# A change to a kernel

A Trainium2 kernel in raw Bass. Each change is traced through the code before it is run; then its result is given, and at the end why.

## The inputs

From the reference program:

~~~python
kernel_name = 'mk_perceiver_d2_seqx_r4_f1c90a'
~~~

The reference program's inputs, by name, type and shape:

~~~text
x: float32 [8, 64, 512]
ctx_1024: float32 [8, 1601, 256]
mask_BxS2_bf1: bool [8, 1601]
L0_xattn_Wq: float32 [512, 512]
L0_xattn_bq: float32 [512]
L0_xattn_Wk: float32 [256, 512]
L0_xattn_bk: float32 [512]
L0_xattn_Wv: float32 [256, 512]
L0_xattn_bv: float32 [512]
L0_xattn_Wkv_dca: float32 [256, 1024]
L0_xattn_bkv_dca: float32 [1024]
L0_xattn_qn_w: float32 [32]
L0_xattn_qn_b: float32 [32]
L0_xattn_kn_w: float32 [32]
L0_xattn_kn_b: float32 [32]
L0_xattn_kn_dca_w: float32 [32]
L0_xattn_kn_dca_b: float32 [32]
L0_xattn_Wo: float32 [512, 512]
L0_xattn_bo: float32 [512]
L0_attn_W_Q: float32 [16, 128, 512]
L0_attn_W_K: float32 [16, 128, 512]
L0_attn_W_V: float32 [16, 128, 512]
L0_attn_W_O: float32 [16, 512, 128]
L0_ffn_gate_w: float32 [8, 512]
L0_ffn_w_up: float32 [1408, 512]
L0_ffn_w_gate: float32 [1408, 512]
L0_ffn_w_down: float32 [512, 1408]
L0_ffn_up_A: float32 [8, 16, 512]
L0_ffn_up_B: float32 [8, 1408, 16]
L0_ffn_gate_A: float32 [8, 16, 512]
L0_ffn_gate_B: float32 [8, 1408, 16]
L0_ffn_down_A: float32 [8, 16, 1408]
L0_ffn_down_B: float32 [8, 512, 16]
L1_xattn_Wq: float32 [512, 2048]
L1_xattn_Wk: float32 [256, 1024]
L1_xattn_Wv: float32 [256, 1024]
L1_xattn_Wo: float32 [2048, 512]
L1_attn_w_qkv: float32 [2560, 512]
L1_attn_w_o: float32 [512, 2048]
L1_ffn_w_up: float32 [1024, 512]
L1_ffn_w_down: float32 [512, 1024]
~~~

## The kernel

This version passes the check below. Parts that the changes do not touch are left out, as marked.

~~~python
from contextlib import ExitStack
import numpy as np
import concourse.bass as bass
import concourse.mybir as mybir
F32 = mybir.dt.float32
F32R = mybir.dt.float32r
BF16 = mybir.dt.bfloat16
U8 = mybir.dt.uint8
U32 = mybir.dt.uint32
ALU = mybir.AluOpType
ACT = mybir.ActivationFunctionType
AX = mybir.AxisListType
P = 128
B, S, D = 8, 64, 512
# ... lines 15 to 17 left out
CC = DKV // P
BANK = 512
FULL = KEYS // P
# ... lines 21 to 24 left out
class Stage:
# ... lines 26 to 36 left out
    def sem(self, name):
        Stage.held.append(self.nc.alloc_semaphore(f"{self.name}_{name}"))
# ... lines 39 to 42 left out
        self.full, self.free = st.sem(f"full{index}"), st.sem(f"free{index}")
# ... lines 44 to 51 left out
class Schedule:
    def __init__(self, steps):
        self.steps, self.part, self.place, self.counts = steps, None, {}, {}
    def begin(self, part):
        self.part = part
# ... lines 57 to 60 left out
    def find(self, part, step, name):
        bank, n = self.place[part, name]
        if part != "prologue":
            n = n + self.counts.get(("prologue", bank), 0) + self.counts.get(("body", bank), 0) * step
# ... lines 65 to 145 left out
class SmallSoftmax:
    def __init__(self, st, scale, mask, groups=T):
# ... lines 148 to 154 left out
        self.max_done = st.sem("max_done")
        self.shifted = st.sem("shifted")
        self.exp_done = st.sem("exp_done")
        self.sum_done = st.sem("sum_done")
        self.inverse_done = st.sem("inverse_done")
        self.probs_ready = st.sem("probs_ready")
        self.probs_flipped = st.sem("probs_flipped")
    def vector_before_exp(self, v, bank, par, n):
# ... lines 163 to 167 left out
        v.tensor_reduce(self.rowmax[:, par, :], L[:, :, :], AX.X, ALU.max).then_inc(self.max_done, 1)
        v.wait_ge(self.max_done, n + 1)
        v.tensor_tensor(L[:, :, :], L[:, :, :], spread(self.rowmax[:, par, :], P), ALU.subtract
                        ).then_inc(self.shifted, 1)
    def scalar_exp(self, act, par, n):
        act.wait_ge(self.shifted, n + 1)
        act.wait_ge(self.probs_flipped, n + 1)
        act.activation(self.probs[par][:, :, :], self.logits[par][:, :, :], ACT.Exp, scale=self.scale
                       ).then_inc(self.exp_done, 1)
    def vector_after_exp(self, v, par, n):
        R = self.probs[par]
        v.wait_ge(self.exp_done, n + 1)
# ... lines 180 to 183 left out
        v.tensor_tensor(R[:, :, :], R[:, :, :], spread(self.rowsum[:, par, :], P), ALU.mult
                        ).then_inc(self.probs_ready, 1)
# ... lines 186 to 190 left out
KT = FULL + 1
QK_EPS = 1e-6
SCALE0 = HD0 ** -0.5
def cross_attention_0(nc, c, d):
    with Stage(nc, "x0") as st:
        ps = st.psum()
        qT = st.sb("qT", [P, HG0, B * S])
# ... lines 198 to 200 left out
        ctxT = st.sb("ctxT", [P, HG0, B * S])
        x0_queries_and_side_keys(nc, c, d, st, ps, qT, wkv, bk, kn, ctxT)
        x0_main_attention(nc, c, d, st, ps, qT, wkv, bk, kn, ctxT)
        x0_output(nc, c, d, st, ps, ctxT)
def x0_queries_and_side_keys(nc, c, d, outer, ps, qT, wkv, bk, kn, ctxT):
    with Stage(nc, "x0a") as st:
# ... lines 207 to 251 left out
        with nc.Block() as block:
            @block.sync
            def _(sp):
                def load(sem, lst, dst, src):
                    sp.dma_start(dst, src).then_inc(sem, 16)
                    lst.append(1)
# ... lines 258 to 268 left out
                N_W.append(1)
# ... lines 270 to 273 left out
            def _(g):
                for j in range(4):
                    rows = slice(32 * j, 32 * j + 32)
                    for tile, w, bias in ((qn, d["L0_xattn_qn_w"], d["L0_xattn_qn_b"]), (kn, d["L0_xattn_kn_w"], d["L0_xattn_kn_b"]),
                                          (sn, d["L0_xattn_kn_dca_w"], d["L0_xattn_kn_dca_b"])):
                        for i, a in enumerate((w, bias)):
                            g.dma_start(tile[rows, i:i + 1], a.rearrange("(p a) -> p a", a=1)).then_inc(loaded_m, 16)
                    for s, a in enumerate((d["L0_xattn_bk"], d["L0_xattn_bv"])):
                        g.dma_start(vbias[rows, 0, 2 * s:2 * s + 2],
# ... lines 283 to 343 left out
            def _(pe):
# ... lines 345 to 383 left out
                def scores(h):
                    rows = slice(32 * (h % 4), 32 * (h % 4) + 32)
                    pe.wait_ge(sm.masked, h + 1)
                    for t in range(T):
                        mm = pe.matmul(ps[:, 4 + h % 2, t * P:(t + 1) * P], qT[rows, h // 4, t * P:(t + 1) * P],
                                       kside[rows, h // 4, :], start=True, stop=True)
                    mm.then_inc(sm.scores_ready, 1)
                def flip(h):
                    pe.wait_ge(sm.probs_ready, h + 1)
# ... lines 393 to 397 left out
                def values(h):
                    rows = slice(32 * (h % 4), 32 * (h % 4) + 32)
# ... lines 400 to 402 left out
                    pe.matmul(ps[rows, 6 + h % 2, :], vside[:, 32 * h:32 * h + 32], probsT[h % 2][:, :],
# ... lines 404 to 415 left out
            def _(act):
# ... lines 417 to 421 left out
                for i in range(T + 1):
                    act.wait_ge(flipped, i + 1)
                    dst, wb = (qT[:, :, i * P:(i + 1) * P], qn) if i < T else (kside[:, :, :], sn)
# ... lines 425 to 434 left out
                def evacuate(h):
                    rows = slice(32 * (h % 4), 32 * (h % 4) + 32)
                    act.wait_ge(o_ready, h + 1)
                    act.activation(ctxT[rows, h // 4, :], ps[rows, 6 + h % 2, :], ACT.Identity,
                                   bias=vbias[rows, 2, h // 4:h // 4 + 1]).then_inc(o_done, 1)
# ... lines 440 to 449 left out
def x0_main_attention(nc, c, d, outer, ps, qT, wkv, bk, kn, ctxT):
    with Stage(nc, "x0b") as st:
        y = st.sb("y", [P, KT, DKV])
# ... lines 453 to 456 left out
        kvar = st.sb("kvar", [P, KT, 8])
        kT = st.sb("kT", [P, HG0, MAIN0])
        vn = st.sb("vn", [P, 2, KT, 8 * HD0])
        qbd = st.sb("qbd", [P, HG0, P])
        rows_sb = [[st.sb(f"rows{g}{u}", [P, MAIN0]) for u in range(2)] for g in range(2)]
# ... lines 462 to 465 left out
        pT = st.sb("pT", [P, KT, 2 * P])
        size = lambda kt: P if kt < FULL else TAIL0
        cols = lambda kt: slice(kt * P, kt * P + size(kt))
        pieces = [(k, 4 * j, 4) for k in range(CC) for j in range(3)] + [(None, FULL, 1)]
        quads = [(0, 4), (4, 4), (8, 4), (FULL, 1)]
        SCALE_LAG, LAG = 4, 5
# ... lines 472 to 495 stand in the diff
                    sched.add(name, 4 + flip % 2)
                    flip += 1
                if op == "K" and k < KT:
                    sched.add(("kv", half, k), kv_bank(half, k))
# ... lines 500 to 504 left out
        full = [st.sem(f"full{i}") for i in range(8)]
        free = [st.sem(f"free{i}") for i in range(8)]
        v_free = st.sem("v_free")
# ... lines 508 to 512 left out
            bank, n = sched.find(part, b, name)
            eng.wait_ge(full[bank], n + 1)
            return ps[:, bank, :], free[bank]
# ... lines 516 to 523 stand in the diff
        kT_done, vn_done = st.sem("kT_done"), st.sem("vn_done")
        yT_hi, yT_done = st.sem("yT_hi"), st.sem("yT_done")
        q_placed = st.sem("q_placed")
        max_done, neg_done = st.sem("max_done"), st.sem("neg_done")
# ... lines 528 to 535 stand in the diff
                body("body", b)
            body("last", B - 1)
        with nc.Block() as block:
            @block.sync
            def _(sp):
                def load(row):
                    sp.dma_start(y[:, 0:FULL, :], row[0:FULL * P].rearrange("(t p) n -> p t n", p=P)
                                 ).then_inc(y_loaded, 16)
                    sp.dma_start(y[0:TAIL0, FULL, :], row[FULL * P:MAIN0]).then_inc(y_loaded, 16)
                load(d["ctx_1024"][0])
                with sp.Fori(0, B - 1) as b:
                    sp.wait_ge(yT_done, len(pieces) * b + len(pieces))
                    sp.sem_inc(apart, 1)
                    load(d["ctx_1024"][bass.ds(b + 1, 1)].rearrange("a k n -> (a k) n"))
            @block.tensor
# ... lines 551 to 562 stand in the diff
                                    mm = pe.transpose(out[:, ch * TAIL0:(ch + 1) * TAIL0],
                                                      y[0:TAIL0, FULL, ch * P:(ch + 1) * P], c.ident[0:TAIL0, 0:TAIL0])
                            else:
                                for t in range(n):
                                    mm = pe.transpose(out[:, t * P:(t + 1) * P], y[:, t0 + t, ch * P:(ch + 1) * P],
                                                      c.ident[:, :])
# ... lines 569 to 578 stand in the diff
                                             start=(ch == 0), stop=(ch == CC - 1))
                            mm.then_inc(done, 1)
# ... lines 581 to 587 stand in the diff
                                                  kx[kt % 2][0:size(kt), 4 * m:4 * m + 4, :].rearrange("p h d -> p (h d)"),
                                                  c.ident[0:size(kt), 0:size(kt)])
# ... lines 590 to 597 stand in the diff
                                rows = slice(64 * u, 64 * u + 64)
                                out, done = wait_free(pe, part, b, ("s", g, i))
                                pe.matmul(out[:, 0:n], qbd[rows, g, :], kT[rows, g, BANK * j:BANK * j + n],
                                          start=True, stop=True).then_inc(done, 1)
                        if op == "F":
                            t0, n = quads[k]
# ... lines 604 to 610 stand in the diff
                                                      rows_sb[g % 2][u][:, cols(t0 + t)], c.ident[:, :])
                                mm.then_inc(done, 1)
                        if op == "V":
                            t0, n = quads[k]
                            for u in range(2):
                                wait_copied(pe, part, b, ("p", g, k, u))
# ... lines 617 to 623 stand in the diff
                            if k == 3:
                                mm.then_inc(full[7], 1)
                steps(pe, body)
# ... lines 627 to 635 stand in the diff
                                             ).then_inc(krstd, 1)
                            g_.wait_ge(krstd, 2 * m + 1)
                            g_.tensor_tensor(kvar[0:n, k, :], kvar[0:n, k, :], c.minus_half[0:n, 0:8], ALU.pow
                                             ).then_inc(krstd, 1)
                steps(g_, body)
            @block.vector
            def _(v):
                v.memset(qbd[:, :, :], 0.0).then_inc(zeroed, 1)
                v.wait_ge(zeroed, 1)
# ... lines 645 to 660 stand in the diff
                            else:
                                hi, lo = (a[:, ch, t0 * P:(t0 + n) * P] for a in yT)
                            split(v, hi, lo, src).then_inc(done, 1)
                            v.sem_inc(apart, 1)
                            wait_copied(v, part, b, ("y", k))
                            v.sem_inc(yT_done, 1)
                        if op == "K":
# ... lines 668 to 689 stand in the diff
                            for i in range(k, k + 2):
                                u, j = i % 2, i // 2
                                n = min(BANK, MAIN0 - BANK * j)
# ... lines 693 to 695 left out
                                                accum_out=chunkmax[:, g % 2, u, j:j + 1]).then_inc(done, 1)
                        if op == "E" and k == 0:
# ... lines 698 to 717 stand in the diff
                        if op == "O":
# ... lines 719 to 732 stand in the diff
                            if ch is None:
                                src = src[:, 0:CC * TAIL0].rearrange("p (k n) -> p k n", k=CC)
                                dst = yT[0][:, :, FULL * P:MAIN0]
                            else:
                                dst = yT[0][:, ch, t0 * P:(t0 + n) * P]
# ... lines 738 to 744 stand in the diff
                                act.activation(sq[k % 2][0:n], kb[k % KB][0:n], ACT.Square).then_inc(sq_done, 1)
                                act.activation(vn[0:n, half, k, :], ps[0:n, kv_bank(half, k), 8 * HD0:16 * HD0], ACT.Copy
                                               ).then_inc(v_free, 1)
                                act.wait_ge(v_free, m + 3)
                                act.sem_inc(vn_done, 1)
                            if k >= LAG:
                                kt = k - LAG
                                src, done = wait_full(act, part, b, ("k", half, kt))
                                act.sem_inc(kx_flipped, 1)
                                src = src[:, 0:2 * P].rearrange("p (g n) -> p g n", g=2)[:, :, 0:size(kt)]
                                act.activation(kT[:, 2 * half:2 * half + 2, cols(kt)], src, ACT.Identity,
                                               scale=kn[:, 0:1], bias=kn[:, 1:2]).then_inc(done, 1)
# ... lines 757 to 763 stand in the diff
                        if op == "F":
# ... lines 765 to 771 stand in the diff
                steps(act, body)
def x0_output(nc, c, d, outer, ps, ctxT):
    with Stage(nc, "x0c") as st:
# ... lines 775 to 777 left out
        with nc.Block() as block:
# ... lines 779 to 784 left out
            def _(pe):
                pe.wait_ge(loaded, 32)
                for t in range(T):
                    for g in range(HG0):
                        mm = pe.matmul(ps[:, t, :], ctxT[:, g, t * P:(t + 1) * P], wo[:, g, :],
# ... lines 790 to 801 left out
def self_attention_0(nc, c, d):
    with Stage(nc, "a0") as st:
# ... lines 804 to 807 left out
        qT = [st.sb(f"qT{u}", [P, B * S]) for u in range(2)]
# ... lines 809 to 823 left out
        with nc.Block() as block:
            @block.sync
            def _(sp):
                sp.dma_start(causal[:, :], c.tables["causal"]).then_inc(mask_loaded, 16)
                def load(u, h):
                    for k, w in enumerate(sources):
# ... lines 830 to 832 left out
                for u in range(2):
                    load(u, slice(u, u + 1))
                with sp.Fori(0, HA // 2 - 1) as i:
                    for u in range(2):
                        flips[1].wait_full(sp, i, 1 + 2 * u)
                        load(u, bass.ds(2 * i + u + 2, 1))
# ... lines 839 to 842 left out
            def _(pe):
# ... lines 844 to 847 left out
                with pe.Fori(0, HA // 2) as i:
# ... lines 849 to 872 left out
                    def scores(u):
# ... lines 874 to 877 left out
                        for t in range(T):
                            mm = pe.matmul(score_banks[u][:, t * P:(t + 1) * P], qT[u][:, t * P:(t + 1) * P],
                                           kT[u][:, t * P:(t + 1) * P], start=True, stop=True)
                        mm.then_inc(sm.scores_ready, 1)
                    def flip_probs(u):
                        f = 8 + u
                        out = flips[f % 2].wait_free(pe, i, f // 2)
                        pe.wait_ge(sm.probs_ready, 2 * i + u + 1)
# ... lines 886 to 914 left out
            def _(act):
# ... lines 916 to 918 left out
                with act.Fori(0, HA // 2) as i:
                    def weights(u):
                        for k in range(4):
# ... lines 922 to 925 left out
                            else:
                                dst = woT[:, bass.ds(2 * i + u, 1), :].rearrange("p a n -> p (a n)")
# ... lines 928 to 933 left out
            def _(v):
# ... lines 935 to 938 left out
                with v.Fori(0, HA // 2) as i:
# ... lines 940 to 942 left out
                    for u in range(2):
                        for k, dst in enumerate((qT[u], kT[u], vn[u])):
# ... lines 945 to 948 left out
                    for u in range(2):
# ... lines 950 to 952 left out
                        copy_ring(6 + u, zT[:, bass.ds(2 * i + u, 1), :].rearrange("p a n -> p (a n)"))
# ... lines 954 to 1104 left out
def ffn_hidden(nc, c, d, ps, cb, mk, a0, ad, bdT):
    with Stage(nc, "fh") as st:
# ... lines 1107 to 1130 left out
        with nc.Block() as block:
            @block.sync
            def _(sp):
                with sp.Fori(0, HT) as i:
                    flips[0].wait_free(sp, i, 0)
                    flips[1].wait_free(sp, i, 0)
                    rows = bass.ds(i * P, P)
                    for k, w in enumerate((d["L0_ffn_w_up"], d["L0_ffn_w_gate"])):
                        sp.dma_start(wn[k][:, :], w[rows, :]).then_inc(loaded, 16)
                    sp.dma_start(wdn[:, :, :], d["L0_ffn_w_down"][:, rows].rearrange("(t p) h -> p t h", p=P)).then_inc(loaded, 16)
                    sp.dma_start(adn[:, :], d["L0_ffn_down_A"][:, :, rows].rearrange("e r h -> (e r) h")).then_inc(loaded, 16)
                    for k, w in enumerate((d["L0_ffn_up_B"], d["L0_ffn_gate_B"])):
                        sp.dma_start(bn[k][:, :].rearrange("p (e r) -> p e r", e=E),
                                     w[:, rows, :].rearrange("e p r -> p e r")).then_inc(loaded, 16)
            @block.tensor
            def _(pe):
# ... lines 1147 to 1149 left out
                with pe.Fori(0, HT) as i:
                    pe.wait_ge(loaded, 96 * i + 96)
                    for f in range(4):
# ... lines 1153 to 1155 left out
                        elif f == 2:
# ... lines 1157 to 1159 left out
                        for j, src in enumerate(srcs):
                            mm = pe.transpose(out[:, j * P:(j + 1) * P], src, c.ident[:, :])
                        mm.then_inc(flips[f % 2].full, 1)
                    for k, (bank, ready) in enumerate(((U, u_ready), (G, g_ready))):
# ... lines 1164 to 1172 left out
                    for k, (bank, ready, read) in enumerate(((U, u_ready, silu_done), (G, g_ready, prod_done))):
# ... lines 1174 to 1183 left out
                for t in range(T):
# ... lines 1185 to 1187 left out
                    cols = slice(t * P, (t + 1) * P)
# ... lines 1189 to 1192 left out
            def _(act):
# ... lines 1194 to 1196 left out
                with act.Fori(0, HT) as i:
                    for f in range(4):
# ... lines 1199 to 1201 left out
                        elif f == 2:
# ... lines 1203 to 1205 left out
                        else:
                            ins = act.activation(wdT[:, bass.ds(i, 1), :].rearrange("p a n -> p (a n)"), src, ACT.Copy)
# ... lines 1208 to 1213 left out
            def _(v):
                v.memset(zeros[:, :], 0.0).then_inc(zeroed, 1)
                v.sem_inc(prod_done, 2)
                with v.Fori(0, HT) as i:
# ... lines 1218 to 1224 left out
                    v.tensor_tensor(mixed[:, bass.ds(i, 1), :].rearrange("p a n -> p (a n)"), ch[0][:, :], ch[1][:, :],
# ... lines 1226 to 1246 left out
def x1_queries(nc, c, d, ps):
    with Stage(nc, "x1a") as st:
# ... lines 1249 to 1252 left out
        qT = [st.sb(f"qT{i}", [P, B * S]) for i in range(2)]
# ... lines 1254 to 1259 left out
        with nc.Block() as block:
# ... lines 1261 to 1273 left out
            def _(pe):
# ... lines 1275 to 1287 left out
                for h in range(H1 + 1):
# ... lines 1289 to 1294 left out
                    if h >= 1:
                        g = h - 1
                        q_banks[g % 2].wait_copied(pe, 0, g // 2)
                        for k in range(CC):
                            out = qy_banks[k].wait_free(pe, 0, g)
                            pe.matmul(out, wkT[:, g // 2, k * P:(k + 1) * P], qT[g % 2][:, :], start=True, stop=True
                                      ).then_inc(qy_banks[k].full, 1)
            @block.scalar
            def _(act):
# ... lines 1304 to 1310 left out
                for h in range(H1):
# ... lines 1312 to 1314 left out
                    act.activation(qT[h % 2][:, :], src, ACT.Copy).then_inc(q_banks[h % 2].free, 1)
# ... lines 1316 to 1323 left out
def x1_attention(nc, c, d, ps, zT):
    with Stage(nc, "x1b") as st:
        y = st.sb("y", [P, KT, DKV])
        yv = st.sb("yv", [P, KT, DKV])
# ... lines 1328 to 1332 left out
        rows_sb = [st.sb(f"rows{u}", [P, KEYS]) for u in range(4)]
# ... lines 1334 to 1338 left out
        pT = [st.sb(f"pT{g}", [P, KT, 2 * P]) for g in range(2)]
        py = [st.sb(f"py{g}", [P, CC, 2 * P]) for g in range(2)]
        GROUPS = PAIRS1 // 2
        size = lambda kt: P if kt < FULL else TAIL1
        cols = lambda kt: slice(kt * P, kt * P + size(kt))
        quads = [(0, 4), (4, 4), (8, 4), (FULL, 1)]
        pieces = [(k, 4 * j, 4) for k in range(CC) for j in range(3)] + [(None, FULL, 1)]
        Y_FLIPS, FLIPS = 8, 8 + 32 + GROUPS
        y_loaded, yv_done = st.sem("y_loaded"), st.sem("yv_done")
# ... lines 1348 to 1352 left out
        max_done, neg_done = st.sem("max_done"), st.sem("neg_done")
        exp_done, inv_done, probs_ready = st.sem("exp_done"), st.sem("inv_done"), st.sem("probs_ready")
# ... lines 1355 to 1367 left out
        with nc.Block() as block:
            @block.sync
            def _(sp):
                sp.dma_start(wv[:, :, :], d["L1_xattn_Wv"].rearrange("(c p) n -> p c n", p=P)).then_inc(wv_loaded, 16)
                with sp.Fori(0, B) as b:
                    sp.wait_ge(yv_done, 2 * b + 2)
                    sp.sem_inc(apart, 1)
                    row = d["ctx_1024"][bass.ds(b, 1)].rearrange("a k n -> (a k) n")
                    sp.dma_start(y[:, 0:FULL, :], row[0:FULL * P].rearrange("(t p) n -> p t n", p=P)
                                 ).then_inc(y_loaded, 16)
                    sp.dma_start(y[0:TAIL1, FULL, :], row[FULL * P:KEYS]).then_inc(y_loaded, 16)
                    sp.wait_ge(mask_done, b + 1)
                    sp.sem_inc(apart, 1)
                    sp.dma_start(mask8[:, :], d["mask_BxS2_bf1"][bass.ds(b, 1), :].partition_broadcast(P)
# ... lines 1382 to 1384 left out
                    sp.dma_start(qy[:, :, :], c.qy_dram[bass.ds(b, 1)].rearrange("a p (c n) -> p (a c) n", c=CC)
                                 ).then_inc(qy_loaded, 16)
            @block.tensor
            def _(pe):
# ... lines 1389 to 1391 left out
                with pe.Fori(0, B) as b:
# ... lines 1393 to 1397 left out
                    pe.wait_ge(y_loaded, 32 * b + 32)
                    for f, (k, t0, n) in enumerate(pieces):
# ... lines 1400 to 1422 left out
                    def flip_probs(g, q):
                        t0, n = quads[q]
                        for u in range(2):
                            out, full = flip_slot(("p", g, q, u))
                            if q == 0:
                                pe.wait_ge(probs_ready, PAIRS1 * b + 2 * g + u + 1)
                                pe.sem_inc(apart, 1)
                            for t in range(n):
                                mm = pe.transpose(out[0:size(t0 + t), t * P:(t + 1) * P],
                                                  rows_sb[(2 * g + u) % 4][:, cols(t0 + t)], c.ident[:, :])
                            mm.then_inc(full, 1)
                    def outputs(g, k, q):
# ... lines 1435 to 1442 left out
                        for t in range(t0, t0 + n):
                            mm = pe.matmul(outs[g % 2].at[:, k * 2 * P:(k + 1) * 2 * P],
                                           yv[0:size(t), t, k * P:(k + 1) * P], pT[g % 2][0:size(t), t, :],
                                           start=(t == 0), stop=(t == KT - 1))
# ... lines 1447 to 1474 left out
            def _(g_):
                g_.sem_inc(yv_done, 2)
                with g_.Fori(0, B) as b:
                    g_.wait_ge(y_loaded, 32 * b + 32)
# ... lines 1479 to 1486 left out
            def _(v):
# ... lines 1488 to 1490 left out
                with v.Fori(0, B) as b:
# ... lines 1492 to 1494 left out
                    def copy_scores(p):
# ... lines 1496 to 1506 left out
                        v.tensor_reduce(rowmax[:, w:w + 1], chunkmax[:, w, :], AX.X, ALU.max).then_inc(max_done, 1)
                        v.wait_ge(max_done, PAIRS1 * b + p + 1)
                        v.tensor_scalar(negmax[:, w:w + 1], rowmax[:, w:w + 1], -SCALE1, None, ALU.mult
                                        ).then_inc(neg_done, 1)
                    def normalise(p):
                        w = p % 4
                        v.wait_ge(exp_done, PAIRS1 * b + p + 1)
                        v.reciprocal(inverse[:, w:w + 1], rowsum[:, w:w + 1]).then_inc(inv_done, 1)
                        v.wait_ge(inv_done, 2 * PAIRS1 * b + 2 * p + 1)
                        v.scalar_tensor_tensor(inverse[:, w:w + 1], rowmax[:, w:w + 1], -0.5 * BIG,
                                               inverse[:, w:w + 1], ALU.is_gt, ALU.mult).then_inc(inv_done, 1)
                        v.wait_ge(inv_done, 2 * PAIRS1 * b + 2 * p + 2)
                        v.tensor_scalar(rows_sb[w][:, :], rows_sb[w][:, :], inverse[:, w:w + 1], None, ALU.mult
                                        ).then_inc(probs_ready, 1)
                    def copy_flips(g):
                        for q, (t0, n) in enumerate(quads):
# ... lines 1523 to 1526 left out
                            m = size(t0)
# ... lines 1528 to 1543 left out
            def _(act):
                for bank in (*flips, *outs):
                    act.sem_inc(bank.free, 1)
                with act.Fori(0, B) as b:
# ... lines 1548 to 1550 left out
                    for f, (k, t0, n) in enumerate(pieces):
# ... lines 1552 to 1560 left out
                    def exps(p):
                        w = p % 4
                        act.wait_ge(neg_done, PAIRS1 * b + p + 1)
                        act.activation(rows_sb[w][:, :], rows_sb[w][:, :], ACT.Exp, scale=SCALE1,
                                       bias=negmax[:, w:w + 1], accum_out=rowsum[:, w:w + 1]).then_inc(exp_done, 1)
                    def copy_flips(g):
                        for q, (t0, n) in enumerate(quads):
# ... lines 1568 to 1570 left out
                            m = size(t0)
# ... lines 1572 to 1576 left out
                    for g in range(GROUPS):
# ... lines 1578 to 1585 left out
                        act.activation(zT[:, 4 * g:4 * g + 4, bass.ds(b * S, S)],
# ... lines 1587 to 1608 left out
HR, KVR, HDR = 32, 4, 64
PAIRSR = HR // KVR // 2
def self_attention_1(nc, c, d):
    with Stage(nc, "a1") as st:
# ... lines 1613 to 1622 left out
        part = [st.sb(f"part{i}", [P, B * S]) for i in range(2)]
        qT = [st.sb(f"qT{i}", [P, B * S]) for i in range(2)]
# ... lines 1625 to 1642 left out
        with nc.Block() as block:
            @block.sync
            def _(sp):
                for dst, src in ((causal, c.tables["causal"]), (cosine, c.tables["cosine"]), (sine, c.tables["sine"]), (turn, c.tables["turn"])):
                    sp.dma_start(dst[:, :], src).then_inc(tables_loaded, 16)
                with sp.Fori(0, KVR) as g:
# ... lines 1649 to 1652 left out
                    sp.dma_start(wqn[:, :, :], w[bass.ds(g * 2 * PAIRSR * HDR, 2 * PAIRSR * HDR), :]
                                 .rearrange("(j p) n -> p j n", p=P)).then_inc(w_loaded, 16)
                    for k in range(2):
                        sp.dma_start(wkvn[k][:, :], w[bass.ds(g * HDR + (HR + KVR * k) * HDR, HDR), :]
                                     ).then_inc(w_loaded, 16)
                    sp.dma_start(won[:, :, :], d["L1_attn_w_o"][:, bass.ds(g * PAIRSR * P, PAIRSR * P)]
# ... lines 1659 to 1663 left out
            def _(pe):
# ... lines 1665 to 1669 left out
                with pe.Fori(0, KVR) as g:
# ... lines 1671 to 1712 left out
                    def scores(m):
# ... lines 1714 to 1716 left out
                        for t in range(T):
                            for u in range(2):
                                rows = slice(HDR * u, HDR * u + HDR)
                                mm = pe.matmul(score_banks[u][:, t * P:(t + 1) * P], qT[m % 2][rows, t * P:(t + 1) * P],
                                               kT[rows, t * P:(t + 1) * P], start=True, stop=True)
                                if t == T - 1:
                                    mm.then_inc(sm.scores_ready, 1)
                    def values(m):
                        for u in range(2):
                            f = W_FLIPS + 2 * m + u
                            out = flip_slot(f)
                            pe.wait_ge(sm.probs_ready, 2 * PAIRSR * g + 2 * m + u + 1)
# ... lines 1729 to 1761 left out
            def _(act):
# ... lines 1763 to 1765 left out
                with act.Fori(0, KVR) as g:
# ... lines 1767 to 1776 left out
                    for m in range(PAIRSR):
                        src = flips[m % 2].wait_full(act, g, (2 + PAIRSR + m) // 2)
                        act.activation(woT[:, bass.ds(g * PAIRSR + m, 1), :].rearrange("p a n -> p (a n)"), src, ACT.Copy
# ... lines 1780 to 1793 left out
            def _(v):
# ... lines 1795 to 1800 left out
                with v.Fori(0, KVR) as g:
# ... lines 1802 to 1811 left out
                    def finish(m):
# ... lines 1813 to 1819 left out
                        v.tensor_copy(zT[:, bass.ds(g * PAIRSR + m, 1), :].rearrange("p a n -> p (a n)"), src
# ... lines 1821 to 1824 left out
                    for m in range(PAIRSR):
                        rotate((1 + m) % 2, 1 + m, qT[m % 2])
# ... lines 1827 to 1838 left out
def ternary_ffn(nc, c, d):
    with Stage(nc, "tf") as st:
# ... lines 1841 to 1850 left out
        half = st.sb("half", [P, 2, 2])
# ... lines 1852 to 1867 left out
        W, XQ, Y = ps[:, 2:4, :], ps[:, 4:6, :], ps[:, 6:8, :]
        with nc.Block() as block:
# ... lines 1870 to 1880 left out
            def _(pe):
# ... lines 1882 to 1898 left out
                for n in range(2 * T):
# ... lines 1900 to 1920 left out
                    for o in range(1 if down else 2):
                        for j in range(chunks):
                            rhs = wT[1][:, j, :] if down else wT[0][:, j, o * BANK:(o + 1) * BANK]
                            mm = pe.matmul(Y[:, o, :], xqT[:, j, :], rhs, start=(j == 0), stop=(j == chunks - 1))
# ... lines 1925 to 1948 left out
            def _(v):
# ... lines 1950 to 1958 left out
                v.tensor_scalar(half[:, 0, :], wscale[:, :], 0.5, None, ALU.mult)
                vec(v, v.tensor_scalar(half[:, 1, :], wscale[:, :], -0.5, None, ALU.mult))
# ... lines 1961 to 2061 left out
~~~

## The check

Each version is built for the chip and then run in the instruction-level simulator with its race detector on. The run must end, and the outputs must be finite and agree with the reference within bounds. A version can fail by a data race, a semaphore race, a deadlock, NaN or inf, wrong values, a read of memory that it has not written, or a refusal by the build. The simulator fills memory that was never written with NaN and refuses most reads of bytes that still belong to an earlier tile. The race detector takes semaphore waits and drains, with what follows from them, as order. Queue order serves between TensorE's matmuls and transposes, except in the row-tile case below; on another engine it does not order a compute instruction's write after an earlier compute instruction's read, whatever the distance. It also counts as data races, when nothing orders them, two engines on one PSUM bank and 32-partition quadrant, reads included; two matmuls from different row tiles of one tiling mode into one bank and quadrant; and two Pool instructions in which different Q7 cores both read or both write the same 16 partitions, the cores being counted from each operand's start partition. A wait on an engine's compute instruction covers its earlier compute instructions. Most reads of SBUF or PSUM bytes last written under another tensor's name are refused, padding included.

## Change 1, to the kernel above

~~~diff
--- before.py
+++ after.py
@@ -472,24 +472,40 @@
         KB = 5
         def window(text):
             return [(w[0], int(w[1:])) for w in text.split()]
-        FIRST = window("S0 S2 K0 S4 K1 S6 E0 K2 E1 K3 N0 K4 N1 K5 F0 K6 F1 V0 F2 V1 F3 V2 V3 O0")
-        SECOND = window("S0 S2 K7 S4 K8 S6 E0 K9 E1 K10 N0 K11 N1 K12 F0 K13 F1 K14 V0 F2 K15 V1 F3 K16 K17 V2 V3 O0")
-        SECOND_Y = window("S0 S2 K7 S4 K8 S6 E0 K9 E1 K10 N0 K11 N1 K12 F0 K13 Y0 F1 K14 Y1 V0 F2 K15 Y2 V1 Y3 F3 "
-                          "K16 Y4 K17 V2 Y5 V3 Y6 O0")
-        def plan(part):
+        EVEN = window("F0 K13 F1 K14 V0 F2 K15 V1 F3 K16 V2 K17 V3 O0 Q0 S0 S2 S4 S6 E0 K0 E1 K1 K2 N0 K3 N1 K4 K5 K6")
+        EVEN_Y = window("F0 K13 Y0 F1 K14 V0 Y1 F2 K15 Y2 V1 F3 K16 Y3 V2 K17 Y4 V3 O0 Y5 S0 Y6 S2 S4 S6 E0 K0 E1 K1 K2 "
+                        "N0 K3 N1 K4 K5 K6")
+        ODD = window("S0 S2 F0 S4 F1 S6 E0 V0 F2 V1 E1 F3 V2 K7 V3 O0 N0 K8 K9 N1 K10 K11 K12")
+        LAST = window("F0 F1 V0 F2 V1 F3 V2 V3 O0")
+        def pieces_of(g, seq, text):
+            out = []
+            for op, k in text:
+                if op == "Y" or op == "K" and (g == 3 or g == 2 and k < KT):
+                    out.append((seq + 1, 0, None, op, k))
+                elif op == "K":
+                    out.append((seq, 0 if g == 0 and k >= KT else 1, None, op, k))
+                elif op in "FVO":
+                    out.append((seq if g else seq - 1, None, (g - 1) % 4, op, k))
+                elif op != "Q" or g == 0:
+                    out.append((seq, None, g, op, k))
+            return out
+        def plan(part, b):
             if part == "prologue":
-                return [(0, None, op, k) for op, k in [("Y", f) for f in range(len(pieces))]
-                        + [("K", s) for s in range(KT + LAG)]]
-            ahead = part == "body"
-            windows = [(1, FIRST), (1, SECOND_Y if ahead else SECOND), (0, FIRST), (0, SECOND)]
-            return [(half, g, op, k) for g, (half, w) in enumerate(windows) for op, k in w
-                    if op != "K" or half or ahead]
+                return ([(0, 0, None, "Y", f) for f in range(len(pieces))]
+                        + [(0, 0, None, "K", k) for k in range(KT + LAG)]
+                        + [e for e in pieces_of(0, 0, EVEN) if e[3] not in "FVO" and (e[3] != "K" or e[4] < KT)])
+            if part == "body":
+                return (pieces_of(1, b, ODD) + pieces_of(2, b, EVEN_Y) + pieces_of(3, b, ODD)
+                        + pieces_of(0, b + 1, EVEN))
+            no_next = lambda es: [e for e in es if e[3] != "K" or e[1] == 1]
+            return (pieces_of(1, b, ODD) + no_next(pieces_of(2, b, EVEN)) + no_next(pieces_of(3, b, ODD))
+                    + pieces_of(0, b + 1, LAST))
         kv_bank = lambda half, k: (3, 6)[(k + half) % 2]
         sched = Schedule(B - 1)
         for part in ("prologue", "body", "last"):
             sched.begin(part)
             flip = 0
-            for half, g, op, k in plan(part):
+            for _seq, half, g, op, k in plan(part, 0):
                 names = {"Y": [("y", k)], "F": [("p", g, k, u) for u in range(2)],
                          "K": [("k", half, k - LAG)] if op == "K" and k >= LAG else []}.get(op, [])
                 for name in names:
@@ -516,8 +532,8 @@
         def wait_copied(eng, part, b, name):
             bank, n = sched.find(part, b, name)
             eng.wait_ge(free[bank], n + 2)
-        def tile_no(part, b, half, s):
-            return s if part == "prologue" else KT + 2 * KT * b + (KT if half == 0 else 0) + s
+        def tile_no(seq, half, k):
+            return 2 * KT * seq + (KT * half + k)
         y_loaded = st.sem("y_loaded")
         kb_done, sq_done, kss_done = st.sem("kb_done"), st.sem("sq_done"), st.sem("kss_done")
         krstd, kx_done, kx_flipped = st.sem("krstd"), st.sem("kx_done"), st.sem("kx_flipped")
@@ -528,8 +544,6 @@
         exp_done, inv_done, probs_ready = st.sem("exp_done"), st.sem("inv_done"), st.sem("probs_ready")
         zeroed = st.sem("zeroed")
         apart = st.sem("apart")
-        def y_no(part, b):
-            return 0 if part == "prologue" else b + 1
         def steps(eng, body):
             body("prologue", 0)
             with eng.Fori(0, B - 1) as b:
@@ -551,12 +565,12 @@
             def _(pe):
                 pe.wait_ge(zeroed, 1)
                 def body(part, b):
-                    for half, g, op, k in plan(part):
+                    for seq, half, g, op, k in plan(part, b):
                         if op == "Y":
                             ch, t0, n = pieces[k]
                             out, done = wait_free(pe, part, b, ("y", k))
                             if k == 0:
-                                pe.wait_ge(y_loaded, 32 * y_no(part, b) + 32)
+                                pe.wait_ge(y_loaded, 32 * seq + 32)
                             pe.sem_inc(apart, 1)
                             if ch is None:
                                 for ch in range(CC):
@@ -569,10 +583,9 @@
                             mm.then_inc(done, 1)
                         if op == "K" and k < KT:
                             if k == 0:
-                                pe.wait_ge(yT_done, len(pieces) * (y_no(part, b) + (half == 0 or 0)) if part == "prologue"
-                                           else len(pieces) * (b + 1 + (half == 0)))
+                                pe.wait_ge(yT_done, len(pieces) * seq + len(pieces))
                             out, done = wait_free(pe, part, b, ("kv", half, k))
-                            pe.wait_ge(v_free, tile_no(part, b, half, k) + 1)
+                            pe.wait_ge(v_free, tile_no(seq, half, k) + 1)
                             for ch in range(CC):
                                 mm = matmul3(pe, out[0:size(k), :], [a[:, ch, cols(k)] for a in yT],
                                              [a[:, ch, half].rearrange("p t n -> p (t n)") for a in wkv],
@@ -581,7 +594,7 @@
                         if op == "K" and k >= LAG:
                             kt = k - LAG
                             out, done = wait_free(pe, part, b, ("k", half, kt))
-                            pe.wait_ge(kx_done, tile_no(part, b, half, kt) + 1)
+                            pe.wait_ge(kx_done, tile_no(seq, half, kt) + 1)
                             pe.sem_inc(apart, 1)
                             for m in range(2):
                                 mm = pe.transpose(out[:, m * P:m * P + size(kt)],
@@ -590,8 +603,8 @@
                             mm.then_inc(done, 1)
                         if op == "S":
                             if k == 0 and g % 2 == 0:
-                                pe.wait_ge(kT_done, KT + 2 * KT * b + (KT if g else 0))
-                                pe.wait_ge(q_placed, 4 * b + 4)
+                                pe.wait_ge(kT_done, 2 * KT * seq + (2 * KT if g else KT))
+                                pe.wait_ge(q_placed, 4 * seq + 4)
                             for i in range(k, k + 2):
                                 u, j = i % 2, i // 2
                                 n = min(BANK, MAIN0 - BANK * j)
@@ -604,7 +617,7 @@
                             for u in range(2):
                                 out, done = wait_free(pe, part, b, ("p", g, k, u))
                                 if k == 0:
-                                    pe.wait_ge(probs_ready, 8 * b + 2 * g + u + 1)
+                                    pe.wait_ge(probs_ready, 8 * seq + 2 * g + u + 1)
                                 pe.sem_inc(apart, 1)
                                 for t in range(n):
                                     mm = pe.transpose(out[0:size(t0 + t), t * P:(t + 1) * P],
@@ -617,7 +630,7 @@
                             if k == 0:
                                 wait_free(pe, part, b, ("o", g))
                                 if g % 2 == 0:
-                                    pe.wait_ge(vn_done, KT + 2 * KT * b + (KT if g else 0))
+                                    pe.wait_ge(vn_done, 2 * KT * seq + (2 * KT if g else KT))
                             for t in range(t0, t0 + n):
                                 mm = pe.matmul(ps[:, 7, 0:2 * P], vn[0:size(t), g // 2, t, (g % 2) * P:(g % 2 + 1) * P],
                                                pT[0:size(t), t, :], start=(t == 0), stop=(t == KT - 1))
@@ -627,9 +640,9 @@
             @block.gpsimd
             def _(g_):
                 def body(part, b):
-                    for half, g, op, k in plan(part):
+                    for seq, half, g, op, k in plan(part, b):
                         if op == "K" and k < KT:
-                            n, m = size(k), tile_no(part, b, half, k)
+                            n, m = size(k), tile_no(seq, half, k)
                             g_.wait_ge(kss_done, m + 1)
                             g_.sem_inc(apart, 1)
                             g_.tensor_scalar(kvar[0:n, k, :], kvar[0:n, k, :], 1.0 / HD0, QK_EPS, ALU.mult, ALU.add
@@ -645,16 +658,11 @@
                 for sem in (*free, v_free, v_free):
                     v.sem_inc(sem, 1)
                 def body(part, b):
-                    if part != "prologue":
-                        for j in range(4):
-                            rows = slice(32 * j, 32 * j + 32)
-                            v.tensor_copy(qbd[rows, :, 64 * (j % 2):64 * (j % 2) + 64],
-                                          qT[rows, :, bass.ds(b * S, S)]).then_inc(q_placed, 1)
-                    for half, g, op, k in plan(part):
+                    for seq, half, g, op, k in plan(part, b):
                         if op == "Y":
                             ch, t0, n = pieces[k]
                             src, done = wait_full(v, part, b, ("y", k))
-                            v.wait_ge(yT_hi, len(pieces) * y_no(part, b) + k + 1)
+                            v.wait_ge(yT_hi, len(pieces) * seq + k + 1)
                             if ch is None:
                                 src = src[:, 0:CC * TAIL0].rearrange("p (k n) -> p k n", k=CC)
                                 hi, lo = (a[:, :, FULL * P:MAIN0] for a in yT)
@@ -668,22 +676,22 @@
                             if k < KT:
                                 n = size(k)
                                 src, done = wait_full(v, part, b, ("kv", half, k))
-                                if k >= KB or part != "prologue":
+                                if k >= KB or part != "prologue" or half:
                                     v.sem_inc(apart, 1)
-                                    v.wait_ge(kx_done, tile_no(part, b, half, k - KB + 1 if k >= KB else 0))
+                                    v.wait_ge(kx_done, tile_no(seq, half, k - KB + 1 if k >= KB else 0))
                                 v.tensor_tensor(kb[k % KB][0:n], src[0:n, 0:8 * HD0].rearrange("p (h d) -> p h d", h=8),
                                                 bk[0:n, 8 * half:8 * half + 8], ALU.add).then_inc(done, 1)
                             if 1 <= k <= KT:
                                 kt = k - 1
                                 n = size(kt)
-                                v.wait_ge(sq_done, tile_no(part, b, half, kt) + 1)
+                                v.wait_ge(sq_done, tile_no(seq, half, kt) + 1)
                                 v.tensor_reduce(kvar[0:n, kt, :], sq[kt % 2][0:n], AX.X, ALU.add).then_inc(kss_done, 1)
                             if SCALE_LAG <= k < KT + SCALE_LAG:
                                 kt = k - SCALE_LAG
                                 n = size(kt)
-                                v.wait_ge(krstd, 2 * tile_no(part, b, half, kt) + 2)
+                                v.wait_ge(krstd, 2 * tile_no(seq, half, kt) + 2)
                                 if kt >= 2:
-                                    v.wait_ge(kx_flipped, tile_no(part, b, half, kt) - 1)
+                                    v.wait_ge(kx_flipped, tile_no(seq, half, kt) - 1)
                                 v.tensor_tensor(kx[kt % 2][0:n], kb[kt % KB][0:n], spread(kvar[0:n, kt, :], HD0), ALU.mult
                                                 ).then_inc(kx_done, 1)
                         if op == "S":
@@ -698,20 +706,25 @@
                             for i in range(4, 8):
                                 wait_copied(v, part, b, ("s", g, i))
                             v.tensor_reduce(negmax[:, g % 2, :], chunkmax[:, g % 2, :, :], AX.X, ALU.max).then_inc(max_done, 1)
-                            v.wait_ge(max_done, 4 * b + g + 1)
+                            v.wait_ge(max_done, 4 * seq + g + 1)
                             v.tensor_scalar(negmax[:, g % 2, :], negmax[:, g % 2, :], -SCALE0, None, ALU.mult
                                             ).then_inc(neg_done, 1)
+                        if op == "Q":
+                            for j in range(4):
+                                rows = slice(32 * j, 32 * j + 32)
+                                v.tensor_copy(qbd[rows, :, 64 * (j % 2):64 * (j % 2) + 64],
+                                              qT[rows, :, bass.ds(seq * S, S)]).then_inc(q_placed, 1)
                         if op == "N":
-                            v.wait_ge(exp_done, 8 * b + 2 * g + k + 1)
+                            v.wait_ge(exp_done, 8 * seq + 2 * g + k + 1)
                             v.reciprocal(inverse[:, g % 2, k:k + 1], rowsum[:, g % 2, k:k + 1]).then_inc(inv_done, 1)
-                            v.wait_ge(inv_done, 8 * b + 2 * g + k + 1)
+                            v.wait_ge(inv_done, 8 * seq + 2 * g + k + 1)
                             v.tensor_scalar(rows_sb[g % 2][k][:, :], rows_sb[g % 2][k][:, :],
                                             inverse[:, g % 2, k:k + 1], None, ALU.mult).then_inc(probs_ready, 1)
                         if op == "F":
                             t0, n = quads[k]
                             src, done = wait_full(v, part, b, ("p", g, k, 1))
                             if k == 0:
-                                v.wait_ge(full[7], 4 * b + g)
+                                v.wait_ge(full[7], 4 * seq + g)
                             m = size(t0)
                             v.tensor_copy(pT[0:m, t0:t0 + n, P:2 * P], src[0:m, 0:n * P].rearrange("p (t n) -> p t n", t=n)
                                           ).then_inc(done, 1)
@@ -719,14 +732,14 @@
                             src, done = wait_full(v, part, b, ("o", g))
                             for j in range(4):
                                 rows = slice(32 * j, 32 * j + 32)
-                                o = ctxT[rows, g, bass.ds(b * S, S)]
+                                o = ctxT[rows, g, bass.ds(seq * S, S)]
                                 ins = v.tensor_tensor(o, src[rows, 64 * j:64 * j + 64], o, ALU.add)
                             ins.then_inc(done, 1)
                 steps(v, body)
             @block.scalar
             def _(act):
                 def body(part, b):
-                    for half, g, op, k in plan(part):
+                    for seq, half, g, op, k in plan(part, b):
                         if op == "Y":
                             ch, t0, n = pieces[k]
                             src, _done = wait_full(act, part, b, ("y", k))
@@ -738,7 +751,7 @@
                             act.activation(dst, src, ACT.Copy).then_inc(yT_hi, 1)
                         if op == "K":
                             if k < KT:
-                                n, m = size(k), tile_no(part, b, half, k)
+                                n, m = size(k), tile_no(seq, half, k)
                                 wait_copied(act, part, b, ("kv", half, k))
                                 if k >= 2:
                                     act.wait_ge(kss_done, m - 1)
@@ -757,7 +770,7 @@
                                 wait_copied(act, part, b, ("k", half, kt))
                                 act.sem_inc(kT_done, 1)
                         if op == "E":
-                            act.wait_ge(neg_done, 4 * b + g + 1)
+                            act.wait_ge(neg_done, 4 * seq + g + 1)
                             act.activation(rows_sb[g % 2][k][:, :], rows_sb[g % 2][k][:, :], ACT.Exp,
                                            scale=SCALE0, bias=negmax[:, g % 2, k:k + 1],
                                            accum_out=rowsum[:, g % 2, k:k + 1]).then_inc(exp_done, 1)
@@ -765,7 +778,7 @@
                             t0, n = quads[k]
                             src, done = wait_full(act, part, b, ("p", g, k, 0))
                             if k == 0:
-                                act.wait_ge(full[7], 4 * b + g)
+                                act.wait_ge(full[7], 4 * seq + g)
                             m = size(t0)
                             act.activation(pT[0:m, t0:t0 + n, 0:P], src[0:m, 0:n * P].rearrange("p (t n) -> p t n", t=n),
                                            ACT.Copy).then_inc(done, 1)
~~~

### Trace

Step 1, the hunks in order.
- Window strings, `pieces_of` and `plan(part, b)`: F, V, O of a group move into the next group's window. Entries become `(seq, half, g, op, k)`, and the schedule loop unpacks five.
- `tile_no(seq, half, k)` replaces the old form, and `y_no` goes.
- PE: waits on `y_loaded`, `yT_done`, `v_free`, `kx_done`, `kT_done`, `q_placed`, `probs_ready`, `vn_done` count by `seq`.
- Pool: `tile_no` only.
- Vector: the `qbd` copy moves from the top of the body to op Q; `max_done`, `exp_done`, `inv_done`, `full[7]` and the `ctxT` index go by `seq`.
- Scalar: `yT_hi` side, `neg_done`, `full[7]`, `tile_no`.

Step 2, the plan by hand. `quads` gives FULL = 12, so KT = 13; LAG = 5 gives K0..K17. The old windows end at Y6, so there are 7 pieces and CC = 2.
- Prologue: Y0..Y6, K0..K17 of half 0 seq 0, then Q0 S0..S6 E0 K0 E1 K1 K2 N0 K3 N1 K4 K5 K6 with half 1, seq 0.
- Body b: window 1 has K7..K12 (half 1, b) and F/V/O of group 0. Window 2 has K13..K17 (half 1, b), Y (b+1), K0..K6 (half 0, b+1) and group 1's outputs. Window 3 has K7..K12 (half 0, b+1) and group 2's outputs. Window 0 of b+1 has K13..K17 (half 0, b+1), K0..K6 (half 1, b+1) and group 3 of seq (b+1)-1 = b.
- Last, b = 7: window 2 keeps only K13..K17 of half 1, window 3 loses its K, and `LAST` yields group 3 of seq 7.

Every tile and every group occurs once, in ascending order. Q under g = 2 in EVEN is dropped by `elif op != "Q" or g == 0`.

Step 3, names in the schedule. Is any `(part, name)` placed twice or looked up in the wrong part? In body, ("kv",1,k) has k 7..12 in windows 1 and 0..6 in window 0; ("kv",0,k) covers 0..12 once. ("p",g,..) appears for g = 0,1,2,3 in windows 1,2,3,0. Each lookup (S with E, F with V, V with O) lies in its own window, hence its own part. `find` still gets the loop's `b`, not `seq`. The lines that add "s" and "o" are left out, but the header still binds `g`, `op`, `k`. No clash appears.

Step 4, tile counts. `2 * KT * seq + (KT * half + k)`: half 0 seq 0 gives 0..12, half 1 gives 13..25, seq 1 half 0 gives 26..38. This equals the issue order. `v_free` starts at 2, and tile m waits for m+1, so tile m-2 has been copied. Bank for half 0 k=12 is 3, for half 1 k=0 is 6, for half 1 k=12 is 6, for the next half 0 k=0 is 3: m-2 is always the same bank. Vector at half 1 K0 in the prologue waits `kx_done >= 13`; the scale of tile 12 ran at K16. The added `or half` is what brings that wait in.

Step 5, Y counts. Body b's Y has seq b+1: PE waits `y_loaded` 32(b+2), and the sync loop has issued loads 0..b+1 by then, since it waits `yT_done` 7b+7. `yT_hi` waits 7(b+1)+k+1. K0 of half 0, seq b+1, waits 7(b+1)+7; prologue plus bodies 0..b make exactly that, and Y6 precedes K0. At b = 6 the load is row 7. Could Y0 overwrite `yT` under K12 of half 1? K12 is in window 1, and Scalar waits for PE's later transposes, which complete in order per the Trainium skill's TensorE page.

Step 6, the moved `qbd` copy. Could Vector write `qbd` while group 3's scores still read it? Before Q, Vector waited for scores of group 3 through `wait_copied` on its own copies at E0. Those copies follow full scores. PE then waits `q_placed` 4*seq+4: seq 0 needs 4, one Q done; seq 7 needs 32, eight done (Q in prologue and seven bodies). The new scores' read of `qbd` after the copy is closed by `pe.wait_ge(q_placed, 4 * seq + 4)`.

Step 7, `kT` and `vn`. S of group 0 waits `kT_done` 26*seq+13; K17 stands before Q0 S0 in EVEN. S of group 2 waits 26*seq+26; K17 of half 1 stands before S0 in EVEN_Y. Half 0's `kT` is next written at K5 of window 2, and group 1's scores were in window 1.

The sharp case is `vn`: group 1's V is now in window 2, the same window whose K0..K6 rewrite `vn` half 0. V3 precedes K0 in the string; Scalar writes only after `wait_copied(act, part, b, ("kv", half, k))`, behind Vector's copy of K0's matmul, which PE issued after V3. The same holds for group 3's V and half 1 in window 0. V of group 2 waits `vn_done` 26*seq+26, filled by K12 of window 1.

Step 8, row buffers over two windows. F of group g runs while group g+1 fills `rows_sb[(g+1) % 2]`, the other buffer. Group g+2's scores come after F3 of g on PE, and Vector copies them only after full. `chunkmax` reads are covered by Vector's `max_done` wait; `negmax` is rewritten after Vector's `exp_done` waits two groups back; `rowsum` is rewritten by Scalar only after `neg_done` of a later Vector instruction. `inverse` is rewritten by `reciprocal` after Vector's F of g-2 waited PE flips that waited `probs_ready`. None is left on Vector queue order alone.

Step 9, `pT` and bank 7. F0 of (seq, g) waits `full[7] >= 4*seq + g`: first F waits 0; group 3 of seq 0, run in window 0 of seq 1, waits 3 and three V3 have run; the last waits 31. V0 waits for `("o", g)` free, and O increments on its fourth add. The `ctxT` slice uses the output's own seq, 0..7.

Step 10, deadlock. All engines walk one order. Does an op need a later position? Pool at K12 waits `kss_done`, raised by Vector at K13 in the next window; between them Vector needs only `krstd` of tile 8 at K12. PE at K k needs `kx_done` from Vector's k-1. F needs N of the previous window; E needs Vector's E0; N needs E. In ODD, PE's F0 between S2 and S4 waits only for the earlier N1 and free flips. No cycle.

Correction to Step 6: full coverage by S copies rests partly on left-out lines, yet PE's order and `wait_copied` on S4..S7 suffice.

Step 11, remaining reuse. `kx[kt % 2]` for kt 0 and 1 has no `kx_flipped` wait; Vector at K4 has waited for K4's matmul, after K17's transposes. `sq` at k < 2 follows Vector's K0 copy. `(b + 1) - 1` and `(b + 1) * S` are index expressions; the first subtraction of this kind is new, and the builder's handling is not printed.

Step 12, weighing. No fault stands. The riskiest access is Scalar's write to `vn` half 0 in window 2 after group 1's values, closed by Scalar's `wait_copied` on "kv" behind PE's in-order V3. The forecast is a pass.

Verdict before the run: it passes the check (chance of passing: 84 in 100).

### Result

The version passed the check.

## Why change 1 passed

A near version failed with a data race:

~~~text
RaceCondition: Single-core race (core 0)
READ(x0b_qbd) without proper synchronization with prior op WRITE(x0b_qbd) which is DVE instruction #1541, but this READ is only synchronized with DVE instructions through #1536.
Prior Instruction I-4453 : DVE TensorCopy out=[dt.float32@x0b_qbd_set:[[512, 32], [128, 4], [1, 64]]] in=[dt.float32@x0_qT_set+448:[[2048, 32], [512, 4], [1, 64]]]  update:S[x0b_q_placed]++1
[cut]
~~~

From that version to this one:

~~~diff
--- before.py
+++ after.py
@@ -481,5 +481,5 @@
             out = []
             for op, k in text:
-                if op in "KY" and g >= 2 and not (g == 2 and k >= KT and op == "K"):
+                if op == "Y" or op == "K" and (g == 3 or g == 2 and k < KT):
                     out.append((seq + 1, 0, None, op, k))
                 elif op == "K":
@@ -487,5 +487,5 @@
                 elif op in "FVO":
                     out.append((seq if g else seq - 1, None, (g - 1) % 4, op, k))
-                else:
+                elif op != "Q" or g == 0:
                     out.append((seq, None, g, op, k))
             return out
~~~

The easiest place to break is the reuse of `EVEN` for group 2 in the "last" part. `EVEN` contains `Q0`, while `EVEN_Y`, used in the body, does not. `elif op != "Q" or g == 0:` drops that Q, so `qbd` is written once per `seq`: once in the prologue and in seven bodies, 8 times 4 = 32 increments of `q_placed`. Group 2's wait at `seq` 7, `4 * seq + 4` = 32, then covers every write.

With the plain `else:`, the "last" part places four more copies before group 2's scores. The message fits: the write reads `x0_qT_set+448`, and 448 = 7 × 64 is `seq` 7. The wait for 32 was already met by the copies for `seq` 7 in the last body trip, so it cannot order the extra ones. The unsynchronised reader is likely group 2's score matmul; the message does not name it.

The rule comes from the message and the stated check: a read must be ordered after a prior write by semaphore waits or drains, or by what follows from them. The count comes from the code. The extra copies would rewrite the same values from the same `qT` slice; their effect on a chip is not run.

The trace in hindsight. Step 2 decided it: it quoted the filter that drops Q under group 2, and Step 6 counted eight placements against a wait of 32. Step 2 did not follow what an unfiltered Q would do, and Step 12 ranked `vn` as riskiest instead.

Step 10 is false in "between them Vector needs only krstd of tile 8 at K12". Vector's K12 also has waits on the "kv" bank, `kx_done`, `sq_done` and `kx_flipped`, and F0 stands between K12 and K13 with its waits on the flip and `full[7]`. PE's F0 needs `probs_ready` from the earlier N1, so no cycle follows.

Step 1 lists the `yT_hi` side under Scalar, whose Y lines do not change apart from the loop header. The changed wait, `v.wait_ge(yT_hi, len(pieces) * seq + k + 1)`, is Vector's.

Steps 3 and 6 rested partly on left-out lines, and Step 11 left the handling of `(b + 1) - 1` open; the pass settles these for the build and the simulator only. Step 11's "new" holds at most for indices: the wait on `tile_no(part, b, half, kt) - 1` already subtracted from an expression of `b` before the change.

To carry over. When one op list is reused for several groups, expand it for each part, the last included, and count each buffer write against the semaphore value its reader waits for: an extra write past that count is not ordered by that wait, even if it stores the same data.
